# A change to a kernel

A Trainium2 kernel in Tile for eight cores. Each change is traced through the code before it is run; then its result is given, and at the end why.

## The inputs

From the reference program:

~~~python
kernel_name = 'mk_prb_d1_jaxref_r4_c1c510'
~~~

The reference program's inputs, by name, type and shape, before any split over the cores:

~~~text
L0_attn_x: bfloat16 [4, 512, 512]
L0_attn_ln1_g: bfloat16 [512]
L0_attn_ln1_b: bfloat16 [512]
L0_attn_ln2_g: bfloat16 [512]
L0_attn_ln2_b: bfloat16 [512]
L0_attn_tm_g: bfloat16 [512]
L0_attn_tm_b: bfloat16 [512]
L0_attn_time_decay: bfloat16 [512]
L0_attn_time_first: bfloat16 [512]
L0_attn_Wk: bfloat16 [512, 512]
L0_attn_Wv: bfloat16 [512, 512]
L0_attn_Wr: bfloat16 [512, 512]
L0_attn_Wo: bfloat16 [512, 512]
L0_attn_bo: bfloat16 [512]
L0_attn_cm_g: bfloat16 [512]
L0_attn_cm_b: bfloat16 [512]
L0_attn_Wck: bfloat16 [512, 2048]
L0_attn_Wcv: bfloat16 [2048, 512]
L0_attn_Wcr: bfloat16 [512, 512]
L0_ffn_Wq: bfloat16 [512, 512]
L0_ffn_Wk: bfloat16 [512, 512]
L0_ffn_Wv: bfloat16 [512, 512]
L0_ffn_Wo: bfloat16 [512, 512]
L0_ffn_w_ln1: bfloat16 [512]
L0_ffn_w_ln2: bfloat16 [512]
L0_ffn_Wr: bfloat16 [8, 512]
L0_ffn_Wg: bfloat16 [8, 1024, 512]
L0_ffn_Wu: bfloat16 [8, 1024, 512]
L0_ffn_Wd: bfloat16 [8, 512, 1024]
~~~

## The kernel

This version passes the check below.

~~~python
import numpy as np
import concourse.bass as bass
from concourse import mybir
from concourse.masks import make_identity
F32 = mybir.dt.float32
BF = mybir.dt.bfloat16
HF = mybir.dt.float16
ACT = mybir.ActivationFunctionType
OP = mybir.AluOpType
AX = mybir.AxisListType.X
GROUPS = [list(range(8))]
H = 512
CAP = 96
NJ = CAP // 16
EC = 8 * CAP
NEG = -30000.0
def input_shard_spec():
    return {"L0_attn_x": (("core_a", "core_b"), None, None)}
def kernel(tc, ins, outs):
    nc = tc.nc
    from contextlib import ExitStack
    with ExitStack() as ctx:
        _body(tc, nc, ins, outs, ctx)
def _body(tc, nc, ins, outs, ctx):
    wp = ctx.enter_context(tc.sbuf_pool(name="wp", bufs=1))
    wk = ctx.enter_context(tc.sbuf_pool(name="wk", bufs=2))
    pp = ctx.enter_context(tc.psum_pool(name="pp", bufs=1))
    def T(shape, dt, name, tag=None):
        return wp.tile(shape, dt, name=name, tag=tag or name)
    def W(shape, dt, tag, bufs=2):
        return wk.tile(shape, dt, name=tag, tag=tag, bufs=bufs)
    def PS(shape=None, dt=F32, tag="pm"):
        return pp.tile(shape or [128, 512], dt, name=tag, tag=tag, bufs=2)
    def PF(shape=None, dt=F32):
        return PS(shape, dt, "pf")
    def PA():
        return pp.tile([128, 2, 512], F32, name="pa", tag="pa", bufs=2)
    def evac(eng, out, in_, scale=None, bias=None):
        if eng == "A":
            nc.scalar.activation(
                out=out, in_=in_, func=ACT.Identity if (bias is not None) else ACT.Copy,
                scale=1.0 if scale is None else scale, **({"bias": bias} if bias is not None else {}),
            )
        elif scale is None and bias is None:
            nc.vector.tensor_copy(out=out, in_=in_)
        elif bias is None:
            nc.vector.tensor_scalar(out=out, in0=in_, scalar1=scale, scalar2=None, op0=OP.mult)
        else:
            nc.vector.tensor_scalar(out=out, in0=in_, scalar1=scale, scalar2=bias, op0=OP.mult, op1=OP.add)
    blocks = []
    def open_block():
        blocks.append(tc.block(schedule_with_timeline_sim=True))
        blocks[-1].__enter__()
    def close_block():
        blocks.pop().__exit__(None, None, None)
    ENG = [mybir.EngineType.PE, mybir.EngineType.Activation, mybir.EngineType.DVE, mybir.EngineType.Pool, mybir.EngineType.SP]
    open_block()
    x_in = ins["L0_attn_x"]
    x_t = T([128, 4, H], BF, "x_t")
    for i in range(2):
        nc.sync.dma_start(out=x_t[:, 2 * i:2 * i + 2, :], in_=x_in[0, i * 256:(i + 1) * 256, :].rearrange("(t p) f -> p t f", p=128))
    pid_v = nc.vector.partition_id()
    ev_v = nc.s_assert_within(nc.vector.snap((pid_v // 2) * 2), 0, 6)
    half_v = nc.vector.snap(pid_v % 2)
    peer_v = nc.s_assert_within(nc.vector.snap(ev_v + 1 - half_v), 0, 7)
    own_v = nc.s_assert_within(nc.vector.snap(half_v * 256), 0, 256)
    oth_v = nc.s_assert_within(nc.vector.snap((1 - half_v) * 256), 0, 256)
    own2_v = nc.s_assert_within(nc.vector.snap(half_v * 2), 0, 2)
    pid_a = nc.scalar.partition_id()
    own2_a = nc.s_assert_within(nc.scalar.snap((pid_a % 2) * 2), 0, 2)
    pid_sp = nc.sync.partition_id()
    half_sp = nc.sync.snap(pid_sp % 2)
    own_off = nc.sync.snap(half_sp * 256)
    oth_off = nc.sync.snap((1 - half_sp) * 256)
    wqkvT = T([128, 3, 4, 256], BF, "wqkvT")
    for i, n in enumerate(("Wk", "Wq", "Wv")):
        nc.sync.dma_start_transpose(out=wqkvT[:, i], in_=ins["L0_ffn_" + n][bass.ds(own_off, 256), :])
    def behind(ld, after):
        if after is not None:
            tc.add_manual_dep(ld.ins, after.ins.name, mybir.DependencyInfo(mybir.DependencyClass.Sync, mybir.DependencyReason.DATA),
                              reason="keep the DMA queues free for the exchange")
    def load_w(name, k0, nk, cols, tag, after=None):
        t = T([128, nk, cols], BF, "w_%s_%d" % (name, k0), tag)
        behind(nc.sync.dma_start(out=t[:], in_=ins[name][k0 * 128:(k0 + nk) * 128, :].rearrange("(k p) f -> p k f", p=128)), after)
        return t
    rows = np.zeros((8, 128, 4), np.float32)
    for r in range(8):
        rows[r, :, 1] = float(r % 2)
        rows[r, :, 2] = 256.0 * (1 - r % 2)
    tab = nc.inline_tensor(rows)
    percore = T([128, 4], F32, "percore")
    hflag, decb = percore[:, 1:2], percore[:, 2:3]
    warm = T([1, 1], F32, "warm")
    nc.vector.memset(warm[:], 0.0)
    nc.scalar.activation(out=warm[:], in_=warm[:], func=ACT.Exp)
    vr1 = T([4, 128], BF, "vr1")
    nc.scalar.dma_start(out=vr1[:], in_=ins["L0_ffn_w_ln1"][:].rearrange("(c p) -> c p", p=128))
    nc.scalar.dma_start(out=percore[:], in_=tab[bass.ds(pid_a, 1), :, :].rearrange("o p f -> (o p) f"))
    def bcast_load(name, after=None):
        t = T([128, H], BF, "b_" + name)
        behind(nc.sync.dma_start(out=t[:], in_=ins[name][None, :].to_broadcast([128, H])), after)
        return t
    vec_names = ["L0_ffn_w_ln2", "L0_attn_tm_g", "L0_attn_tm_b", "L0_attn_cm_g", "L0_attn_cm_b", "L0_attn_time_first", "L0_attn_time_decay"]
    vrow = T([28, 128], BF, "vrow")
    for i, n in enumerate(vec_names):
        nc.scalar.dma_start(out=vrow[4 * i:4 * i + 4, :], in_=ins[n][:].rearrange("(c p) -> c p", p=128))
    wr_n = T([8, H], BF, "wr_n")
    nc.scalar.dma_start(out=wr_n[:], in_=ins["L0_ffn_Wr"][:, :])
    ln1g, ln1b = bcast_load("L0_attn_ln1_g"), bcast_load("L0_attn_ln1_b")
    woT = T([128, 4, H], BF, "woT")
    pe_sp = bass.ds(pid_sp, 1)
    wgT = T([128, 4, 1024], BF, "wgT")
    wuT = T([128, 4, 1024], BF, "wuT")
    wdT = T([128, 8, H], BF, "wdT")
    for i, off in enumerate((own_off, oth_off)):
        nc.sync.dma_start_transpose(out=woT[:, 2 * i:2 * i + 2, :], in_=ins["L0_ffn_Wo"][:, bass.ds(off, 256)])
    nc.sync.dma_start_transpose(out=wgT[:], in_=ins["L0_ffn_Wg"][pe_sp, :, :].rearrange("o t f -> (o t) f"))
    nc.sync.dma_start_transpose(out=wuT[:], in_=ins["L0_ffn_Wu"][pe_sp, :, :].rearrange("o t f -> (o t) f"))
    nc.sync.dma_start_transpose(out=wdT[:], in_=ins["L0_ffn_Wd"][pe_sp, :, :].rearrange("o t f -> (o t) f"))
    rwv = load_w("L0_attn_Wv", 0, 4, 512, "rwv")
    rwo = load_w("L0_attn_Wo", 0, 4, 512, "rwo")
    bo_r = T([1, H], BF, "bo_r")
    nc.sync.dma_start(out=bo_r[:], in_=ins["L0_attn_bo"][None, :])
    ident = T([128, 128], BF, "ident")
    make_identity(nc, ident[:])
    mhalf = T([128, 4], F32, "mhalf")
    nc.gpsimd.memset(mhalf[:], -0.5)
    wsrc = T([128, 512], BF, "wsrc")
    nc.vector.memset(wsrc[:], 0.0)
    def pe_warm(n, src, pool):
        ps = pool()
        for _ in range(n):
            nc.tensor.matmul(ps[:], src[:, 0:128], src[:, 0:512], start=True, stop=True)
    pe_warm(13, wsrc, PF)
    def stats(src_ap, mv_ap):
        st = W([128, 6], F32, "bnst", 4)
        nc.vector.bn_stats(out=st[:], in_=src_ap)
        nc.vector.bn_aggr(out=mv_ap, in_=st[:])
    def rstd(out, var, eps, n=1):
        t = W([128, 4], F32, "rst", 4)
        nc.gpsimd.tensor_scalar(out=t[:, 0:n], in0=var, scalar1=1.0, scalar2=eps, op0=OP.mult, op1=OP.add)
        nc.gpsimd.tensor_tensor(out=out, in0=t[:, 0:n], in1=mhalf[:, 0:n], op=OP.pow)
    I32 = mybir.dt.int32
    def rstd_v(out, var, eps, n):
        x = W([128, 2], F32, "nx", 2)
        y = W([128, 2], F32, "ny", 2)
        z = W([128, 2], F32, "nz", 2)
        x, y, z = x[:, 0:n], y[:, 0:n], z[:, 0:n]
        nc.vector.tensor_scalar(out=x, in0=var, scalar1=1.0, scalar2=eps, op0=OP.mult, op1=OP.add)
        nc.vector.tensor_scalar(out=z.bitcast(I32), in0=x.bitcast(I32), scalar1=1, scalar2=None, op0=OP.logical_shift_right)
        nc.vector.tensor_scalar(out=y.bitcast(I32), in0=z.bitcast(I32), scalar1=-1, scalar2=0x5F3759DF, op0=OP.mult, op1=OP.add)
        for it in range(2):
            nc.vector.scalar_tensor_tensor(out=z, in0=y, scalar=-0.5, in1=x, op0=OP.mult, op1=OP.mult)
            nc.vector.tensor_tensor(out=z, in0=z, in1=y, op=OP.mult)
            nc.vector.scalar_tensor_tensor(out=out if it else y, in0=z, scalar=1.5, in1=y, op0=OP.add, op1=OP.mult)
    mv0 = T([128, 4, 5], F32, "mv0")
    ah = T([128, 4, H], BF, "ah")
    def chain(out, var, e2, n):
        t = W([128, 4], F32, "rst", 4)
        nc.gpsimd.tensor_scalar(out=t[:, 0:n], in0=var, scalar1=1.0 + e2, scalar2=e2 * 1e-5, op0=OP.mult, op1=OP.add)
        nc.gpsimd.tensor_tensor(out=out, in0=t[:, 0:n], in1=mhalf[:, 0:n], op=OP.pow)
    for t0 in (0, 2):
        for t in (t0, t0 + 1):
            stats(x_t[:, t, :], mv0[:, t, 0:2])
        chain(mv0[:, t0:t0 + 2, 4], mv0[:, t0:t0 + 2, 1], 1e-5, 2)
    for t in range(4):
        nc.vector.tensor_scalar(out=ah[:, t, :], in0=x_t[:, t, :], scalar1=mv0[:, t, 0:1], scalar2=mv0[:, t, 4:5],
                                op0=OP.subtract, op1=OP.mult)
    rstd(mv0[:, :, 2], mv0[:, :, 1], 1e-5, 4)
    chain(mv0[:, :, 3], mv0[:, :, 1], 1e-12, 4)
    mvo = T([128, 2, 5], F32, "mvo")
    nc.vector.tensor_copy(out=mvo[:], in_=mv0[:, bass.ds(own2_v, 2), :])
    m01 = T([128, 128], BF, "m01")
    nc.gpsimd.memset(m01[:], 1.0)
    nc.gpsimd.affine_select(out=m01[:], in_=m01[:], compare_op=OP.is_ge, fill=0.0, base=0, pattern=[[1, 128]], channel_multiplier=-1)
    tri = T([128, 128], BF, "tri")
    nc.gpsimd.memset(tri[:], 0.0)
    nc.gpsimd.affine_select(out=tri[:], in_=tri[:], compare_op=OP.is_ge, fill=1.0, base=0, pattern=[[-1, 128]], channel_multiplier=1)
    ones = T([128, 128], BF, "ones")
    nc.gpsimd.memset(ones[:], 1.0)
    tio = T([128, 256], F32, "tio")
    nc.gpsimd.iota(tio[:], pattern=[[-1, 256]], base=255, channel_multiplier=0, allow_small_or_imprecise_dtypes=True)
    iop = T([128, CAP, 8], BF, "iop")
    nc.gpsimd.iota(iop[:], pattern=[[1, CAP], [0, 8]], base=0, channel_multiplier=0, allow_small_or_imprecise_dtypes=True)
    ident16 = T([128, 128], HF, "ident16")
    nc.gpsimd.tensor_copy(out=ident16[:], in_=ident[:])
    ps = PS([128, 4], BF)
    nc.tensor.transpose(ps[:], vr1[:], ident[0:4, 0:4])
    w1v = T([128, 4], F32, "w1v")
    nc.vector.tensor_copy(out=w1v[:], in_=ps[:])
    pe_warm(3, wsrc, PF)
    ahT = T([128, 4, H], BF, "ahT")
    for t0 in range(0, 4, 2):
        ps = PS([128, 4, 256], BF)
        for t in range(2):
            if t0 + t:
                pe_warm(2, wsrc, PF)
            for c in range(4):
                nc.tensor.transpose(ps[:, c, t * 128:(t + 1) * 128], ah[:, t0 + t, c * 128:(c + 1) * 128], ident[:])
        for c in range(4):
            evac(("VVVA" if t0 == 0 else "VAVA")[c], ahT[:, c, t0 * 128:(t0 + 2) * 128], ps[:, c, :], scale=w1v[:, c:c + 1])
    vt_ps = PF([128, 28], BF)
    nc.tensor.transpose(vt_ps[:], vrow[:], ident[0:28, 0:28])
    vec = T([128, 7, 4], F32, "vec")
    nc.vector.tensor_copy(out=vec[:].rearrange("p a b -> p (a b)"), in_=vt_ps[:])
    w2v, tmg, tmb, cmg, cmb, tfv, tdv = [vec[:, i, :] for i in range(7)]
    omtf = T([128, 4], F32, "omtf")
    nc.gpsimd.tensor_scalar(out=omtf[:], in0=tfv, scalar1=-1.0, scalar2=1.0, op0=OP.mult, op1=OP.add)
    kT = T([128, 2, H], BF, "kT")
    qT = T([128, 2, H], BF, "qT")
    vv = T([128, 4, 8, 33], BF, "vv")
    nc.gpsimd.memset(vv[:, :, :, 32:33], 1.0)
    def qk_proj(c, pool):
        for m, dst in ((0, kT), (1, qT)):
            ps = pool()
            for k in range(4):
                nc.tensor.matmul(ps[:], wqkvT[:, m, k, c * 128:(c + 1) * 128], ahT[:, k, :], start=k == 0, stop=k == 3)
            evac("AV"[m], dst[:, c, :], ps[:])
    def v_proj(t0):
        ps = PF([128, 2, 256])
        for t in range(2):
            for k in range(4):
                nc.tensor.matmul(ps[:, t, :], ahT[:, k, (t0 + t) * 128:(t0 + t + 1) * 128], wqkvT[:, 2, k, :], start=k == 0, stop=k == 3)
        evac("V", vv[:, t0:t0 + 2, :, 0:32], ps[:].rearrange("p t (h d) -> p t h d", d=32))
    hN = T([128, 4, 256], BF, "hN")
    scale = 32.0 ** -0.5
    mm = nc.tensor.matmul
    SK = dict(skip_group_check=True)
    rcs = T([128, 4, 4, 2, 1], F32, "rcs")
    def attn_scores(ul, kq, qq):
        pt = {}
        for kbs in ((0,), (1, 3), (2,)):
            pa = PA()
            spans = []
            o = 0
            for kb in kbs:
                spans.append((kb, o))
                o += 512 - kb * 128
            for j in range(2):
                g = 32 * (2 * ul + j)
                for n, (kb, o0) in enumerate(spans):
                    w = 512 - kb * 128
                    mm(pa[:, j, o0:o0 + w], kq(g, kb * 128, kb * 128 + 128), qq(g, kb * 128, 512), start=n == 0,
                       stop=n == len(spans) - 1, **SK)
            p = W([128, 2, o], BF, "p%d" % kbs[0], 2)
            nc.scalar.activation(out=p[:], in_=pa[:, :, 0:o], func=ACT.Exp, scale=scale)
            for kb, o0 in spans:
                pt[kb] = (p, o0)
                nc.vector.tensor_tensor(out=p[:, :, o0:o0 + 128], in0=p[:, :, o0:o0 + 128],
                                        in1=m01[:].unsqueeze(1).to_broadcast([128, 2, 128]), op=OP.mult)
        return pt
    def attn_av(pt, vh, rc, hn):
        ou = PS([128, 4, 2, 33])
        first = True
        for j in range(2):
            for qt in range(4):
                for kb in range(qt + 1):
                    p, o0 = pt[kb]
                    a = o0 + (qt - kb) * 128
                    mm(ou[:, qt, j, :], p[:, j, a:a + 128], vh(kb, j), start=first, stop=kb == qt, **SK)
                    first = False
        nc.vector.reciprocal(out=rc, in_=ou[:, :, :, 32:33])
        nc.vector.tensor_tensor(out=hn.rearrange("p q (h d) -> p q h d", d=32),
                                in0=ou[:, :, :, 0:32], in1=rc.to_broadcast([128, 4, 2, 32]), op=OP.mult)
    def scores(u):
        c = u // 2
        return attn_scores(u % 2, lambda g, a, b: kT[g:g + 32, c, a:b], lambda g, a, b: qT[g:g + 32, c, a:b])
    def av(u, pt):
        attn_av(pt, lambda kb, j: vv[:, kb, 2 * u + j, :], rcs[:, u], hN[:, :, u * 64:(u + 1) * 64])
    kq_dram = nc.dram_tensor("kq_scratch", [2, 256, H], BF)
    def exact_attention():
        maskw = T([128, 896], BF, "maskw")
        nc.gpsimd.memset(maskw[:], 0.0)
        nc.gpsimd.affine_select(out=maskw[:], in_=maskw[:], compare_op=OP.is_ge, fill=NEG, base=384, pattern=[[-1, 896]], channel_multiplier=1)
        for m, src in ((0, kT), (1, qT)):
            nc.sync.dma_start(out=kq_dram[m].rearrange("(c p) t -> p c t", p=128), in_=src[:])
        with tc.For_i(0, 8) as h:
            kqh = W([32, 2, H], BF, "p0", 2)
            nc.sync.dma_start(out=kqh[:], in_=kq_dram[:, bass.ds(h * 32, 32), :].rearrange("m p t -> p m t"))
            vh = W([128, 4, 32], BF, "tm", 2)
            nc.vector.tensor_copy(out=vh[:], in_=vv[:, :, bass.ds(h, 1), 0:32].rearrange("p k o d -> p k (o d)"))
            with tc.For_i(0, 4) as qt:
                qh = W([32, 128], BF, "aff", 2)
                nc.vector.tensor_copy(out=qh[:], in_=kqh[:, 1, bass.ds(qt * 128, 128)])
                ps = PF()
                mm(ps[:], qh[:], kqh[:, 0, :], start=True, stop=True)
                sc = W([128, H], F32, "p1", 2)
                nc.vector.tensor_tensor(out=sc[:], in0=ps[:], in1=maskw[:, bass.ds(384 - qt * 128, 512)], op=OP.add)
                st = W([128, 4], F32, "rst", 4)
                nc.vector.tensor_reduce(out=st[:, 0:1], in_=sc[:], axis=AX, op=OP.max)
                nc.vector.tensor_scalar(out=st[:, 1:2], in0=st[:, 0:1], scalar1=-scale, scalar2=None, op0=OP.mult)
                pr = W([128, H], BF, "p2", 2)
                nc.scalar.activation(out=pr[:], in_=sc[:], func=ACT.Exp, scale=scale, bias=st[:, 1:2], accum_out=st[:, 2:3])
                nc.vector.reciprocal(out=st[:, 3:4], in_=st[:, 2:3])
                ps = PF([128, H], BF)
                for kb in range(4):
                    nc.tensor.transpose(ps[:, kb * 128:(kb + 1) * 128], pr[:, kb * 128:(kb + 1) * 128], ident[:])
                prT = W([128, H], BF, "p2", 2)
                nc.vector.tensor_copy(out=prT[:], in_=ps[:])
                ps = PS([128, 32])
                for kb in range(4):
                    mm(ps[:], prT[:, kb * 128:(kb + 1) * 128], vh[:, kb, :], start=kb == 0, stop=kb == 3)
                nc.vector.tensor_scalar(out=hN[:, bass.ds(qt, 1), bass.ds(h * 32, 32)].rearrange("p o d -> p (o d)"), in0=ps[:],
                                        scalar1=st[:, 3:4], scalar2=None, op0=OP.mult)
    qk_proj(0, PS)
    pt0 = scores(0)
    v_proj(0)
    v_proj(2)
    av(0, pt0)
    pt1 = scores(1)
    av(1, pt1)
    qk_proj(1, PF)
    for u in (2, 3):
        av(u, scores(u))
    okc = T([128, 32], F32, "okc")
    okd = T([128, 32], F32, "okd")
    cnt = T([128, 1], F32, "cnt")
    cntb = T([128, 1], BF, "cntb")
    flag = T([1, 1], mybir.dt.int32, "flag")
    rcf = rcs[:].rearrange("p a b c d -> p (a b c d)")
    nc.vector.tensor_scalar(out=okc[:], in0=rcf, scalar1=1e-30, scalar2=None, op0=OP.is_ge)
    nc.vector.scalar_tensor_tensor(out=okd[:], in0=rcf, scalar=1e30, in1=okc[:], op0=OP.is_le, op1=OP.mult, accum_out=cnt[:])
    nc.vector.tensor_copy(out=cntb[:], in_=cnt[:])
    ps = PS([1, 1])
    nc.tensor.matmul(ps[:], cntb[:], ones[:, 0:1], start=True, stop=True)
    nc.vector.tensor_copy(out=flag[:], in_=ps[:])
    wrT = T([128, 4, 8], BF, "wrT")
    ps = PF([128, 4, 8], BF)
    for k in range(4):
        nc.tensor.transpose(ps[:, k, :], wr_n[:, k * 128:(k + 1) * 128], ident[0:8, 0:8])
    for k in range(4):
        evac("V", wrT[:, k, :], ps[:, k, :], scale=w2v[:, k:k + 1])
    def affine_ln(src, mean, rs, g, b, dst):
        t = W([128, H], HF, "aff", 2)
        nc.gpsimd.tensor_scalar(out=t[:], in0=src, scalar1=mean, scalar2=rs, op0=OP.subtract, op1=OP.mult)
        nc.vector.tensor_tensor(out=t[:], in0=t[:], in1=g[:], op=OP.mult)
        nc.vector.tensor_tensor(out=t[:], in0=t[:], in1=b[:], op=OP.add)
        mv = W([128, 2], F32, "affmv", 2)
        stats(t[:], mv[:])
        rr = W([128, 1], F32, "affr", 2)
        rstd(rr[:], mv[:, 1:2], 1e-12)
        nc.vector.tensor_scalar(out=dst, in0=t[:], scalar1=mv[:, 0:1], scalar2=rr[:], op0=OP.subtract, op1=OP.mult)
    def to_chan(src, dst, g, b, engs):
        for c in range(4):
            ps = PF([128, 256], HF)
            for t in range(2):
                nc.tensor.transpose(ps[:, t * 128:(t + 1) * 128], src[:, t, c * 128:(c + 1) * 128], ident16[:])
            evac(engs[c], dst[:, c, 1:257], ps[:], scale=g[:, c:c + 1], bias=b[:, c:c + 1])
    x_own = T([128, 2, H], BF, "x_own")
    nc.scalar.copy(out=x_own[:], in_=x_t[:, bass.ds(own2_a, 2), :])
    xlh = T([128, 2, H], HF, "xlh")
    for t in range(2):
        affine_ln(x_own[:, t, :], mvo[:, t, 0:1], mvo[:, t, 3:4], ln1g, ln1b, xlh[:, t, :])
    xn = T([128, 2, H], BF, "xn")
    for t in range(2):
        nc.gpsimd.tensor_scalar(out=xn[:, t, :], in0=x_own[:, t, :], scalar1=mvo[:, t, 0:1], scalar2=mvo[:, t, 2:3],
                                op0=OP.subtract, op1=OP.mult)
    xlT = T([128, 4, 257], HF, "xlT")
    to_chan(xlh, xlT, tmg, tmb, "VVVV")
    hpay = T([128, 512], BF, "hpay")
    okv = nc.values_load(flag[0:1, 0:1], engines=ENG, min_val=0, max_val=4096)
    close_block()
    with tc.If(okv < 4096, preferred_fallthrough_block=False):
        exact_attention()
    open_block()
    hT = T([128, 4, 256], BF, "hT")
    for c in range(2):
        ps = PS([128, H], BF)
        for t in range(4):
            nc.tensor.transpose(ps[:, t * 128:(t + 1) * 128], hN[:, t, c * 128:(c + 1) * 128], ident[:])
        nc.vector.tensor_copy(out=hpay[:, c * 256:(c + 1) * 256], in_=ps[:, bass.ds(oth_v, 256)])
        nc.vector.tensor_copy(out=hT[:, c, :], in_=ps[:, bass.ds(own_v, 256)])
    hrec = T([128, 8, 512], BF, "hrec")
    with tc.collective(replica_groups=GROUPS, shared_outs=[hrec[:]], sems=1, stream="moe") as cc:
        inc = cc.remote_dma_broadcast_einops(hrec[:], hpay[:],
                                             remote_sem=cc.sems[0], repeat="R p f -> S p R f")
        cc.wait_inc(cc.sems[0], inc, acquire=[hrec[:]])
    decbias = T([128, 4], F32, "decbias")
    nc.vector.tensor_scalar(out=decbias[:], in0=tdv, scalar1=decb, scalar2=None, op0=OP.mult)
    dec = T([128, 4, 256], HF, "dec")
    for c in range(4):
        nc.scalar.activation(out=dec[:, c, :], in_=tio[:], func=ACT.Exp, scale=tdv[:, c:c + 1], bias=decbias[:, c:c + 1])
    pay1 = T([128, 8], F32, "pay1")
    for c in range(4):
        ps = PF([128, 256])
        for k in range(4):
            nc.tensor.matmul(ps[:], rwv[:, k, c * 128:(c + 1) * 128], xlT[:, k, 1:257], start=k == 0, stop=k == 3)
        jk = W([128, 256], F32, "jk", 1)
        nc.vector.scalar_tensor_tensor(out=jk[:], in0=ps[:], scalar=1.0, in1=dec[:, c, :], op0=OP.mult, op1=OP.mult,
                                       accum_out=pay1[:, c:c + 1])
    nc.vector.tensor_copy(out=pay1[:, 4:8], in_=xlT[:, :, 256])
    rec1 = T([128, 8, 8], F32, "rec1")
    with tc.collective(replica_groups=GROUPS, shared_outs=[rec1[:]], sems=1, stream="rwkv") as cc:
        inc = cc.remote_dma_broadcast_einops(rec1[:], pay1[:], remote_sem=cc.sems[0], repeat="R p f -> S p R f")
        cc.wait_inc(cc.sems[0], inc, acquire=[rec1[:]])
    h_arrived = nc.vector.tensor_copy(out=hT[:, 2:4, :], in_=hrec[:, bass.ds(peer_v, 1), :].rearrange("p o (c t) -> p (o c) t", c=2))
    pair1 = T([128, 2, 8], F32, "pair1")
    p1_arrived = nc.vector.tensor_copy(out=pair1[:], in_=rec1[:, bass.ds(ev_v, 2), :])
    rwr = load_w("L0_attn_Wr", 0, 4, 512, "rwr", p1_arrived)
    ln2g, ln2b = bcast_load("L0_attn_ln2_g", p1_arrived), bcast_load("L0_attn_ln2_b", p1_arrived)
    wck = [load_w("L0_attn_Wck", 0, 2, 2048, "wck0", p1_arrived)]
    wck.append(load_w("L0_attn_Wck", 2, 2, 2048, "wck1", p1_arrived))
    wcr = load_w("L0_attn_Wcr", 0, 4, 512, "wcr", p1_arrived)
    xp = T([128, 2, H], BF, "xp")
    ssq = T([128, 2], F32, "ssq")
    r2 = T([128, 2], F32, "r2")
    xr = T([128, 2, H], BF, "xr")
    xpT = T([128, 4, 256], BF, "xpT", "qT")
    for t in range(2):
        ps = PS()
        for k in range(4):
            nc.tensor.matmul(ps[:], hT[:, k, t * 128:(t + 1) * 128], woT[:, k, :], start=k == 0, stop=k == 3)
        nc.vector.tensor_tensor(out=xp[:, t, :], in0=ps[:], in1=xn[:, t, :], op=OP.add)
        junk = W([128, H], BF, "p2", 2)
        nc.scalar.activation(out=junk[:], in_=xp[:, t, :], func=ACT.Square, accum_out=ssq[:, t:t + 1])
    t2s = T([128, 2], F32, "t2s")
    nc.gpsimd.tensor_scalar(out=t2s[:], in0=ssq[:], scalar1=1.0 / H, scalar2=1e-5, op0=OP.mult, op1=OP.add)
    nc.gpsimd.tensor_tensor(out=r2[:], in0=t2s[:], in1=mhalf[:, 0:2], op=OP.pow)
    for c0 in range(0, 4, 2):
        ps = PS([128, 2, 256], BF)
        for c in range(2):
            for t in range(2):
                nc.tensor.transpose(ps[:, c, t * 128:(t + 1) * 128], xp[:, t, (c0 + c) * 128:(c0 + c + 1) * 128], ident[:])
        evac("V" if c0 else "A", xpT[:, c0:c0 + 2, :], ps[:])
    lg = PS([128, 2, 8])
    for t in range(2):
        for k in range(4):
            nc.tensor.matmul(lg[:, t, :], xpT[:, k, t * 128:(t + 1) * 128], wrT[:, k, :], start=k == 0, stop=k == 3)
    pe_warm(6, xpT[:].rearrange("p c t -> p (c t)"), PF)
    lgs = T([128, 2, 8], F32, "lgs")
    nc.vector.tensor_tensor(out=lgs[:], in0=lg[:], in1=r2[:].unsqueeze(2).to_broadcast([128, 2, 8]), op=OP.mult)
    for t in range(2):
        nc.vector.tensor_scalar(out=xr[:, t, :], in0=xp[:, t, :], scalar1=r2[:, t:t + 1], scalar2=None, op0=OP.mult)
    top = T([128, 2, 8], F32, "top")
    for t in range(2):
        nc.vector.max(out=top[:, t, :], in_=lgs[:, t, :])
    mask = T([128, 2, 8], BF, "mask")
    cw = T([128, 2, 8], F32, "cw")
    ntop = T([128, 2], F32, "ntop")
    den = T([128, 2], F32, "den")
    nc.vector.tensor_tensor(out=mask[:], in0=lgs[:], in1=top[:, :, 1:2].to_broadcast([128, 2, 8]), op=OP.is_ge)
    posp = PS([128, 2, 8])
    nc.tensor.matmul(posp[:, 0, :], tri[:], mask[:, 0, :], start=True, stop=True)
    nc.tensor.matmul(posp[:, 1, :], tri[:], mask[:, 1, :], start=True, stop=False)
    nc.tensor.matmul(posp[:, 1, :], ones[:], mask[:, 0, :], start=False, stop=True)
    posm = T([128, 2, 8], F32, "posm")
    nc.vector.tensor_scalar(out=posm[:], in0=mask[:], scalar1=-1000.0, scalar2=1000.0, op0=OP.mult, op1=OP.add)
    nc.vector.tensor_tensor(out=posm[:], in0=posm[:], in1=posp[:], op=OP.add)
    posb = T([128, 2, 8], BF, "posb")
    nc.vector.tensor_copy(out=posb[:], in_=posm[:])
    dsp = T([128, 2, CAP, 8], BF, "dsp")
    for t in range(2):
        nc.vector.tensor_tensor(out=dsp[:, t], in0=iop[:], in1=posb[:, t, :].unsqueeze(1).to_broadcast([128, CAP, 8]), op=OP.is_equal)
    xs = T([128, 8, 4, CAP], BF, "xs")
    xe = T([128, 8, 4, CAP], BF, "xe")
    for k in range(4):
        pa = PA()
        for s in range(2):
            for t in range(2):
                nc.tensor.matmul(pa[:, s, 0:4 * CAP], xr[:, t, k * 128:(k + 1) * 128], dsp[:, t, s * CAP // 2:(s + 1) * CAP // 2, :], start=t == 0, stop=t == 1)
        evac("A" if k % 2 else "V", xs[:, :, k, :].rearrange("p e (s i) -> p s e i", s=2), pa[:, :, 0:4 * CAP].rearrange("p s (i e) -> p s e i", e=8),
             scale=w2v[:, k:k + 1])
    with tc.collective(replica_groups=GROUPS, shared_outs=[xe[:]], sems=1, stream="moe") as cc:
        inc = cc.remote_dma_broadcast_einops(xe[:].rearrange("p s k i -> p s (k i)"), xs[:].rearrange("p s k i -> p s (k i)"),
                                             remote_sem=cc.sems[0], rearrange="R p S f -> S p R f")
        cc.wait_inc(cc.sems[0], inc, acquire=[xe[:]])
    ovf = T([128, 2, 8], F32, "ovf")
    ocn = T([128, 1], F32, "ocn")
    ocb = T([128, 1], BF, "ocb")
    oflag = T([1, 1], mybir.dt.int32, "oflag")
    nc.vector.tensor_scalar(out=ovf[:], in0=posm[:], scalar1=CAP - 0.5, scalar2=None, op0=OP.is_ge)
    nc.vector.scalar_tensor_tensor(out=ovf[:], in0=posm[:], scalar=500.0, in1=ovf[:], op0=OP.is_le, op1=OP.mult, accum_out=ocn[:])
    nc.vector.tensor_copy(out=ocb[:], in_=ocn[:])
    ps = PS([1, 1])
    nc.tensor.matmul(ps[:], ocb[:], ones[:, 0:1], start=True, stop=True)
    nc.vector.tensor_copy(out=oflag[:], in_=ps[:])
    nc.vector.tensor_scalar(out=ntop[:], in0=top[:, :, 0], scalar1=-1.0, scalar2=None, op0=OP.mult)
    for t in range(2):
        nc.scalar.activation(out=cw[:, t, :], in_=lgs[:, t, :], func=ACT.Exp, bias=ntop[:, t:t + 1])
    nc.vector.tensor_tensor(out=cw[:], in0=cw[:], in1=mask[:], op=OP.mult)
    nc.vector.tensor_reduce(out=den[:], in_=cw[:], axis=AX, op=OP.add)
    nc.vector.reciprocal(out=den[:], in_=den[:])
    nc.vector.tensor_tensor(out=cw[:], in0=cw[:], in1=den[:].unsqueeze(2).to_broadcast([128, 2, 8]), op=OP.mult)
    nc.vector.tensor_tensor(out=ovf[:], in0=ovf[:], in1=cw[:], op=OP.mult)
    close_block()
    open_block()
    base = T([128, 2, H], F32, "base")
    for t in range(2):
        nc.gpsimd.tensor_tensor(out=base[:, t, :], in0=x_own[:, t, :], in1=xp[:, t, :], op=OP.add)
    vmx = T([128, 4], F32, "vmx")
    nc.vector.tensor_tensor(out=vmx[:], in0=pair1[:, 0, 0:4], in1=pair1[:, 1, 0:4], op=OP.add)
    vmb = T([128, 4, 128], BF, "vmb")
    nc.vector.tensor_copy(out=vmb[:], in_=vmx[:].unsqueeze(2).to_broadcast([128, 4, 128]))
    nc.vector.tensor_scalar(out=xlT[:, :, 0], in0=pair1[:, 0, 4:8], scalar1=hflag, scalar2=None, op0=OP.mult)
    mixT = T([128, 4, 256], HF, "mixT")
    for c in range(4):
        tm = W([128, 256], HF, "tm", 2)
        nc.vector.tensor_scalar(out=tm[:], in0=xlT[:, c, 0:256], scalar1=omtf[:, c:c + 1], scalar2=None, op0=OP.mult)
        nc.vector.scalar_tensor_tensor(out=mixT[:, c, :], in0=xlT[:, c, 1:257], scalar=tfv[:, c:c + 1], in1=tm[:], op0=OP.mult, op1=OP.add)
    ups = PF()
    for k in range(4):
        nc.tensor.matmul(ups[:], vmb[:, k, :], rwo[:, k, :], start=k == 0, stop=False)
    nc.tensor.matmul(ups[:], ones[0:1, :], bo_r[:], start=False, stop=True)
    uh = T([128, H], HF, "uh")
    evac("A", uh[:], ups[:], scale=0.5)
    x2 = T([128, 2, H], HF, "x2")
    xch = T([128, 2, H], HF, "xch", "kT")
    mvx = T([128, 2, 2], F32, "mvx")
    mvy = T([128, 2, 2], F32, "mvy")
    rsx = T([128, 2], F32, "rsx")
    rsy = T([128, 2], F32, "rsy")
    affx = T([128, 2, H], HF, "affx", "xlh2")
    for t in range(2):
        ps = PF()
        for k in range(4):
            nc.tensor.matmul(ps[:], mixT[:, k, t * 128:(t + 1) * 128], rwr[:, k, :], start=k == 0, stop=k == 3)
        th = W([128, H], BF, "th", 2)
        nc.scalar.activation(out=th[:], in_=ps[:], func=ACT.Tanh, scale=0.5)
        tmp = W([128, H], HF, "tmpx", 2)
        nc.vector.scalar_tensor_tensor(out=tmp[:], in0=th[:], scalar=1.0, in1=uh[:], op0=OP.add, op1=OP.mult)
        nc.vector.tensor_tensor(out=x2[:, t, :], in0=tmp[:], in1=xn[:, t, :], op=OP.add)
        stats(x2[:, t, :], mvx[:, t, :])
    rstd_v(rsx[:], mvx[:, :, 1], 1e-12, 2)
    ov = nc.values_load(oflag[0:1, 0:1], engines=ENG, min_val=0, max_val=4096)
    close_block()
    with tc.If(ov > 0, preferred_fallthrough_block=False):
        wgf, wuf = ins["L0_ffn_Wg"], ins["L0_ffn_Wu"]
        with tc.For_i(0, 8) as e:
            with tc.For_i(0, 8) as ic:
                gu = W([128, 2, H], BF, "p0", 2)
                dn = W([128, 4, 128], BF, "p2", 2)
                nc.sync.dma_start(out=gu[:, 0, :], in_=wgf[bass.ds(e, 1), bass.ds(ic * 128, 128), :].rearrange("o p f -> p (o f)"))
                nc.sync.dma_start(out=gu[:, 1, :], in_=wuf[bass.ds(e, 1), bass.ds(ic * 128, 128), :].rearrange("o p f -> p (o f)"))
                nc.sync.dma_start(out=dn[:], in_=ins["L0_ffn_Wd"][bass.ds(e, 1), :, bass.ds(ic * 128, 128)].rearrange("o (t p) f -> p (o t) f", p=128))
                ps = PF([128, 4, 256], BF)
                for k in range(4):
                    for m in range(2):
                        nc.tensor.transpose(ps[:, k, m * 128:(m + 1) * 128], gu[:, m, k * 128:(k + 1) * 128], ident[:])
                guT = W([128, 4, 256], BF, "p1", 2)
                for k in range(4):
                    evac("V", guT[:, k, :], ps[:, k, :], scale=w2v[:, k:k + 1])
                ps = PF([128, H], BF)
                for k in range(4):
                    nc.tensor.transpose(ps[:, k * 128:(k + 1) * 128], dn[:, k, :], ident[:])
                dnT = W([128, H], BF, "th", 2)
                evac("V", dnT[:], ps[:])
                for t in range(2):
                    ps = PS([128, 256])
                    for k in range(4):
                        nc.tensor.matmul(ps[:], xpT[:, k, t * 128:(t + 1) * 128], guT[:, k, :], start=k == 0, stop=k == 3)
                    sg = W([128, 128], BF, "aff", 2)
                    nc.scalar.activation(out=sg[:], in_=ps[:, 0:128], func=ACT.Silu, scale=r2[:, t:t + 1])
                    av = W([128, 128], BF, "tm", 2)
                    nc.vector.scalar_tensor_tensor(out=av[:], in0=ps[:, 128:256], scalar=r2[:, t:t + 1], in1=sg[:], op0=OP.mult, op1=OP.mult)
                    ps = PF([128, 128], BF)
                    nc.tensor.transpose(ps[:], av[:], ident[:])
                    aT = W([128, 128], BF, "fin", 4)
                    evac("V", aT[:], ps[:])
                    ps = PS()
                    nc.tensor.matmul(ps[:], aT[:], dnT[:], start=True, stop=True)
                    nc.vector.scalar_tensor_tensor(out=base[:, t, :], in0=ps[:], scalar=ovf[:, t, bass.ds(e, 1)], in1=base[:, t, :], op0=OP.mult, op1=OP.add)
    open_block()
    xe_arrived = nc.gpsimd.tensor_copy(out=warm[:], in_=xe[0:1, 0, 0, 0:1])
    wcv = [load_w("L0_attn_Wcv", 4 * i, 4, 512, ("wcv0", "wcv1", "ahT", "ah")[i], xe_arrived) for i in range(4)]
    for t in range(2):
        a = affx[:, t, :]
        nc.vector.tensor_scalar(out=a, in0=x2[:, t, :], scalar1=mvx[:, t, 0:1], scalar2=rsx[:, t:t + 1], op0=OP.subtract, op1=OP.mult)
        nc.vector.tensor_tensor(out=a, in0=a, in1=ln2g[:], op=OP.mult)
        nc.vector.tensor_tensor(out=a, in0=a, in1=ln2b[:], op=OP.add)
        stats(a, mvy[:, t, :])
    rstd_v(rsy[:], mvy[:, :, 1], 1e-12, 2)
    for t in range(2):
        nc.vector.tensor_scalar(out=xch[:, t, :], in0=affx[:, t, :], scalar1=mvy[:, t, 0:1], scalar2=rsy[:, t:t + 1], op0=OP.subtract, op1=OP.mult)
        nc.gpsimd.tensor_tensor(out=base[:, t, :], in0=base[:, t, :], in1=x2[:, t, :], op=OP.add)
    xcT = T([128, 4, 257], HF, "xcT")
    to_chan(xch, xcT, cmg, cmb, "VAVA")
    pay2 = T([128, 4], HF, "pay2")
    nc.vector.tensor_copy(out=pay2[:], in_=xcT[:, :, 256])
    rec2 = T([128, 8, 4], HF, "rec2")
    with tc.collective(replica_groups=GROUPS, shared_outs=[rec2[:]], sems=1, stream="rwkv") as cc:
        inc = cc.remote_dma_broadcast_einops(rec2[:], pay2[:], remote_sem=cc.sems[0], repeat="R p f -> S p R f")
        cc.wait_inc(cc.sems[0], inc, acquire=[rec2[:]])
    nc.vector.tensor_scalar(out=xcT[:, :, 0], in0=rec2[:, bass.ds(ev_v, 1), :].rearrange("p o f -> p (o f)"),
                            scalar1=hflag, scalar2=None, op0=OP.mult)
    cwT = T([128, 2, NJ, 128], BF, "cwT")
    for t in range(2):
        dw = W([128, NJ, 8, 16], BF, "dw", 1)
        nc.vector.tensor_tensor(out=dw[:].rearrange("p j e i -> p j i e"), in0=dsp[:, t].rearrange("p (j i) e -> p j i e", i=16),
                                in1=cw[:, t, :].unsqueeze(1).unsqueeze(1).to_broadcast([128, NJ, 16, 8]), op=OP.mult)
        ps = PF([128, NJ, 128], BF)
        for j in range(NJ):
            nc.tensor.transpose(ps[:, j, :], dw[:, j].rearrange("p e i -> p (e i)"), ident[:])
        evac("V", cwT[:, t], ps[:])
    actT = [T([128, 4, EC], BF, "actT0", "wqkvT"), T([128, 4, EC], BF, "actT1")]
    HN = EC // 2
    for it in range(8):
        hg = PA()
        hu = PA()
        for (dst, w) in ((hg, wgT), (hu, wuT)):
            for k in range(4):
                for s in range(2):
                    nc.tensor.matmul(dst[:, s, 0:HN], w[:, k, it * 128:(it + 1) * 128], xe[:, :, k, :].rearrange("p r (j i) -> p j r i", i=16)[:, s * (NJ // 2):(s + 1) * (NJ // 2)],
                                     start=k == 0, stop=k == 3)
        sg = W([128, 2, HN], BF, "p1", 2)
        nc.scalar.activation(out=sg[:], in_=hg[:, :, 0:HN], func=ACT.Silu)
        nc.vector.tensor_tensor(out=actT[it // 4][:, it % 4, :].rearrange("p (s n) -> p s n", s=2), in0=hu[:, :, 0:HN], in1=sg[:], op=OP.mult)
    out = outs[0]
    yr = []
    ys = T([128, 2, NJ, 256], BF, "ys", "xs")
    for n in range(2):
        y = T([128, NJ, 256], BF, "yr%d" % n)
        for j in range(NJ):
            ps = PS([128, 256])
            for it in range(8):
                nc.tensor.matmul(ps[:], actT[it // 4][:, it % 4, j * 128:(j + 1) * 128], wdT[:, it, n * 256:(n + 1) * 256], start=it == 0, stop=it == 7)
            evac("A" if j % 2 else "V", ys[:, n, j, :], ps[:])
        with tc.collective(replica_groups=GROUPS, shared_outs=[y[:]], sems=1, stream="moe") as cc:
            inc = cc.remote_dma_broadcast_einops(y[:].rearrange("p j f -> p (j f)"), ys[:, n].rearrange("p j f -> p (j f)"),
                                                 remote_sem=cc.sems[0], rearrange="R (S i) f -> S (R i) f")
            cc.wait_inc(cc.sems[0], inc, acquire=[y[:]])
        yr.append(y)
    kcT = T([128, 16, 256], BF, "kcT", "hrec")
    for f0 in range(0, 16, 2):
        ps = PF([128, 2, 256])
        for f in range(2):
            for k in range(4):
                nc.tensor.matmul(ps[:, f, :], wck[k // 2][:, k % 2, (f0 + f) * 128:(f0 + f + 1) * 128], xcT[:, k, 0:256],
                                 start=k == 0, stop=k == 3)
        kr = W([128, 2, 256], BF, "kr", 2)
        nc.scalar.activation(out=kr[:], in_=ps[:], func=ACT.Relu)
        nc.vector.tensor_tensor(out=kcT[:, f0:f0 + 2, :], in0=kr[:], in1=kr[:], op=OP.mult)
    for n in range(2):
        for t in range(2):
            fs = slice(n * 256, (n + 1) * 256)
            ps = PF([128, 2, 256])
            for k in range(4):
                nc.tensor.matmul(ps[:, 0, :], xcT[:, k, 1 + t * 128:129 + t * 128], wcr[:, k, fs], start=k == 0, stop=k == 3)
            th = W([128, 256], BF, "th2", 2)
            nc.scalar.activation(out=th[:], in_=ps[:, 0, :], func=ACT.Tanh, scale=0.5)
            for f in range(16):
                nc.tensor.matmul(ps[:, 1, :], kcT[:, f, t * 128:(t + 1) * 128], wcv[f // 4][:, f % 4, fs], start=f == 0, stop=f == 15)
            rv = W([128, 256], F32, "p0", 2)
            nc.vector.scalar_tensor_tensor(out=rv[:], in0=th[:], scalar=1.0, in1=ps[:, 1, :], op0=OP.add, op1=OP.mult)
            nc.vector.scalar_tensor_tensor(out=base[:, t, fs], in0=rv[:], scalar=0.5, in1=base[:, t, fs], op0=OP.mult, op1=OP.add)
            pn = 2 * t + n
            ps = PS([128, 256])
            for j in range(NJ):
                nc.tensor.matmul(ps[:], cwT[:, t, j, :], yr[n][:, j, :], start=j == 0, stop=j == NJ - 1)
            fin = W([128, 256], BF, "fin", 4)
            nc.vector.tensor_tensor(out=fin[:], in0=ps[:], in1=base[:, t, fs], op=OP.add)
            every = T([128, 8, 256], BF, "every%d" % pn, ("woT", "x_t", "rwv", "woT")[pn])
            with tc.collective(replica_groups=GROUPS, shared_outs=[every[:]], sems=1, stream="moe") as cc:
                inc = cc.remote_dma_broadcast_einops(every[:], fin[:], remote_sem=cc.sems[0], repeat="R p f -> S p R f")
                cc.wait_inc(cc.sems[0], inc, acquire=[every[:]])
            for b in range(4):
                nc.sync.dma_start(out=out[b, :, fs].rearrange("(r t p) f -> t p r f", t=2, p=128)[t], in_=every[:, 2 * b:2 * b + 2, :])
    close_block()
~~~

## The check

Each version is built for the chip and then run in the instruction-level simulator with its race detector on. The run must end, and the outputs must be finite and agree with the reference within bounds. A version can fail by a data race, a semaphore race, a deadlock, NaN or inf, wrong values, a read of memory that it has not written, or a refusal by the build. The simulator fills memory that was never written with NaN and refuses most reads of bytes that still belong to an earlier tile. Tile gives a tile its slot at its first write; tiles of one tag take their slots in the order in which the code first writes them, while other ready work may be reordered; a deadlock over slots is found when the kernel is built. The race detector takes semaphore waits and drains, with what follows from them, as order. Queue order serves between TensorE's matmuls and transposes, except in the row-tile case below; on another engine it does not order a compute instruction's write after an earlier compute instruction's read, whatever the distance. It also counts as data races, when nothing orders them, two engines on one PSUM bank and 32-partition quadrant, reads included; two matmuls from different row tiles of one tiling mode into one bank and quadrant; and two Pool instructions in which different Q7 cores both read or both write the same 16 partitions, the cores being counted from each operand's start partition. A wait on an engine's compute instruction covers its earlier compute instructions. Most reads of SBUF or PSUM bytes last written under another tensor's name are refused, padding included.

## Change 1, to the kernel above

~~~diff
--- before.py
+++ after.py
@@ -67,7 +67,7 @@
     oth_v = nc.s_assert_within(nc.vector.snap((1 - half_v) * 256), 0, 256)
     own2_v = nc.s_assert_within(nc.vector.snap(half_v * 2), 0, 2)
     pid_a = nc.scalar.partition_id()
-    own2_a = nc.s_assert_within(nc.scalar.snap((pid_a % 2) * 2), 0, 2)
+    own2_g = nc.s_assert_within(nc.gpsimd.snap((nc.gpsimd.partition_id() % 2) * 2), 0, 2)
     pid_sp = nc.sync.partition_id()
     half_sp = nc.sync.snap(pid_sp % 2)
     own_off = nc.sync.snap(half_sp * 256)
@@ -75,6 +75,8 @@
     wqkvT = T([128, 3, 4, 256], BF, "wqkvT")
     for i, n in enumerate(("Wk", "Wq", "Wv")):
         nc.sync.dma_start_transpose(out=wqkvT[:, i], in_=ins["L0_ffn_" + n][bass.ds(own_off, 256), :])
+    x_own = T([128, 2, H], BF, "x_own")
+    nc.sync.dma_start(out=x_own[:], in_=x_in[0, bass.ds(own_off, 256), :].rearrange("(t p) f -> p t f", p=128))
     def behind(ld, after):
         if after is not None:
             tc.add_manual_dep(ld.ins, after.ins.name, mybir.DependencyInfo(mybir.DependencyClass.Sync, mybir.DependencyReason.DATA),
@@ -169,7 +171,7 @@
     rstd(mv0[:, :, 2], mv0[:, :, 1], 1e-5, 4)
     chain(mv0[:, :, 3], mv0[:, :, 1], 1e-12, 4)
     mvo = T([128, 2, 5], F32, "mvo")
-    nc.vector.tensor_copy(out=mvo[:], in_=mv0[:, bass.ds(own2_v, 2), :])
+    nc.gpsimd.tensor_copy(out=mvo[:], in_=mv0[:, bass.ds(own2_g, 2), :])
     m01 = T([128, 128], BF, "m01")
     nc.gpsimd.memset(m01[:], 1.0)
     nc.gpsimd.affine_select(out=m01[:], in_=m01[:], compare_op=OP.is_ge, fill=0.0, base=0, pattern=[[1, 128]], channel_multiplier=-1)
@@ -194,7 +196,7 @@
         ps = PS([128, 4, 256], BF)
         for t in range(2):
             if t0 + t:
-                pe_warm(2, wsrc, PF)
+                pe_warm(1, wsrc, PF)
             for c in range(4):
                 nc.tensor.transpose(ps[:, c, t * 128:(t + 1) * 128], ah[:, t0 + t, c * 128:(c + 1) * 128], ident[:])
         for c in range(4):
@@ -268,6 +270,17 @@
     def av(u, pt):
         attn_av(pt, lambda kb, j: vv[:, kb, 2 * u + j, :], rcs[:, u], hN[:, :, u * 64:(u + 1) * 64])
     kq_dram = nc.dram_tensor("kq_scratch", [2, 256, H], BF)
+    hT = T([128, 4, 256], BF, "hT")
+    hpay = T([128, 512], BF, "hpay")
+    def heads_out():
+        pss = [PS([128, H], BF) for _ in range(2)]
+        for c in range(2):
+            for t in range(4):
+                nc.tensor.transpose(pss[c][:, t * 128:(t + 1) * 128], hN[:, t, c * 128:(c + 1) * 128], ident[:])
+        for c in range(2):
+            nc.vector.tensor_copy(out=hpay[:, c * 256:(c + 1) * 256], in_=pss[c][:, bass.ds(oth_v, 256)])
+        for c in range(2):
+            nc.vector.tensor_copy(out=hT[:, c, :], in_=pss[c][:, bass.ds(own_v, 256)])
     def exact_attention():
         maskw = T([128, 896], BF, "maskw")
         nc.gpsimd.memset(maskw[:], 0.0)
@@ -303,15 +316,14 @@
                 nc.vector.tensor_scalar(out=hN[:, bass.ds(qt, 1), bass.ds(h * 32, 32)].rearrange("p o d -> p (o d)"), in0=ps[:],
                                         scalar1=st[:, 3:4], scalar2=None, op0=OP.mult)
     qk_proj(0, PS)
-    pt0 = scores(0)
+    pts = [scores(0)]
     v_proj(0)
     v_proj(2)
-    av(0, pt0)
-    pt1 = scores(1)
-    av(1, pt1)
     qk_proj(1, PF)
-    for u in (2, 3):
-        av(u, scores(u))
+    for u in range(1, 4):
+        pts.append(scores(u))
+        av(u - 1, pts[u - 1])
+    av(3, pts[3])
     okc = T([128, 32], F32, "okc")
     okd = T([128, 32], F32, "okd")
     cnt = T([128, 1], F32, "cnt")
@@ -324,6 +336,7 @@
     ps = PS([1, 1])
     nc.tensor.matmul(ps[:], cntb[:], ones[:, 0:1], start=True, stop=True)
     nc.vector.tensor_copy(out=flag[:], in_=ps[:])
+    heads_out()
     wrT = T([128, 4, 8], BF, "wrT")
     ps = PF([128, 4, 8], BF)
     for k in range(4):
@@ -346,8 +359,6 @@
             for t in range(2):
                 nc.tensor.transpose(ps[:, t * 128:(t + 1) * 128], src[:, t, c * 128:(c + 1) * 128], ident16[:])
             evac(engs[c], dst[:, c, 1:257], ps[:], scale=g[:, c:c + 1], bias=b[:, c:c + 1])
-    x_own = T([128, 2, H], BF, "x_own")
-    nc.scalar.copy(out=x_own[:], in_=x_t[:, bass.ds(own2_a, 2), :])
     xlh = T([128, 2, H], HF, "xlh")
     for t in range(2):
         affine_ln(x_own[:, t, :], mvo[:, t, 0:1], mvo[:, t, 3:4], ln1g, ln1b, xlh[:, t, :])
@@ -362,14 +373,8 @@
     close_block()
     with tc.If(okv < 4096, preferred_fallthrough_block=False):
         exact_attention()
+        heads_out()
     open_block()
-    hT = T([128, 4, 256], BF, "hT")
-    for c in range(2):
-        ps = PS([128, H], BF)
-        for t in range(4):
-            nc.tensor.transpose(ps[:, t * 128:(t + 1) * 128], hN[:, t, c * 128:(c + 1) * 128], ident[:])
-        nc.vector.tensor_copy(out=hpay[:, c * 256:(c + 1) * 256], in_=ps[:, bass.ds(oth_v, 256)])
-        nc.vector.tensor_copy(out=hT[:, c, :], in_=ps[:, bass.ds(own_v, 256)])
     hrec = T([128, 8, 512], BF, "hrec")
     with tc.collective(replica_groups=GROUPS, shared_outs=[hrec[:]], sems=1, stream="moe") as cc:
         inc = cc.remote_dma_broadcast_einops(hrec[:], hpay[:],
~~~

### Trace

1. The hunks, in order.
 - Registers: `own2_a` (Activation) goes and `own2_g` (Pool register, range 0 to 2) comes.
 - `x_own` [128,2,512] BF is now filled by a sync DMA from `x_in` at row `own_off`.
 - `mvo` copy moves from the Vector engine to Pool, indexed by `own2_g`.
 - `pe_warm(2, ...)` becomes `pe_warm(1, ...)` in the `ahT` loop, tag "pf".
 - New `hT`, `hpay` (pool wp, one slot per tag) and a function `heads_out` that takes two "pm" tiles.
 - Attention order: `qk_proj(1, PF)` earlier, `scores(u)` ahead of `av(u - 1)`; tags p0, p1, p2, pa, pm, pf.
 - `heads_out()` is called after `flag`.
 - The old `x_own` tile and its scalar copy are removed.
 - `heads_out()` is called inside the `tc.If`; the old `hT` and its transpose loop after the If are removed.

2. Registers. Does anything still use `own2_a`? Its one reader was `nc.scalar.copy(out=x_own[:], in_=x_t[:, bass.ds(own2_a, 2), :])`, which is removed. `pid_a` stays for the `tab` load. `own2_v` has no reader left, which leaves only an idle snap. Closed.

3. `x_own` by DMA. For core 0, `own_off` = 0, giving rows 0..255; for core 1 it is 256, giving rows 256..511. `"(t p) f -> p t f"` puts row 128t+p at [p, t]. The old source was `x_t` slots 0,1 or 2,3, which held rows `i*256 + t*128 + p`: the same rows. The destination is SBUF with dim 0 as the partition, dtype BF on both sides as in the `x_t` load, so no cast is needed on the SP queue. `own_off` is an SP register and the DMA is on SP. The input is read-only DRAM. The readers `affine_ln`, `xn` and `base` come after this write, under the same tile. It sits beside transposes on the same queue; the Trainium skill's DMA page says a transpose next to ordinary DMAs needs nothing. Closed.

4. `mvo` on Pool. Both sides are SBUF, F32, [128,2,5]; `own2_g` is at most 2, so the slice ends at 4 of 4. Who writes the columns? `stats` on Vector fills 0:2, while `rstd` and `chain` on Pool fill 2, 3 and 4, all before the copy in code order. All operands start at partition 0 with 128 partitions, so each Q7 core meets only its own 16 partitions. Tile supplies the semaphore from Vector. Closed.

5. `pe_warm(1, wsrc, PF)`. One matmul with `start=True, stop=True` still writes the tile; nobody reads it. Closed.

6. Attention slots. Each `scores(u)` takes one p0, one p1 and one p2 tile, two slots each.
 - u=0: slot 0.
 - Loop u=1: `scores(1)` takes slot 1, then `av(0, pts[0])` frees slot 0.
 - u=2: `scores(2)` waits for the release by `av(0)`, whose inputs are already written; then `av(1)`.
 - u=3: `scores(3)` waits for `av(1)`; then `av(2)`, and `av(3)` after the loop.
 No tile waits on an instruction later in the code. `scores(2)` reads `kT[.., 1, ..]`, written by `qk_proj(1, PF)` ahead of the loop. `v_proj(0)` and `v_proj(2)` precede the first `av`. The "pa" tiles are each consumed by their own exp. Closed.

7. PSUM in `heads_out`. Two "pm" tiles of [128,512] BF are 1024 bytes each, one bank each. "pm" has two slots. Is a third needed at once? The preceding `PS([1, 1])` is released by the copy to `flag`, and `wrT` uses "pf". Bank total: pm 2, pf 2, pa 2×2 = 8 of 8, unchanged. Transposes into `pss[1]` while Vector reads `pss[0]` are in different banks. Outputs are BF as the input is. `oth_v` is at most 256, and 256+256 = 512 stays in bounds. Closed.

8. `hT` and `hpay` as names. `heads_out` refers to `hpay` and `hT` as free names of `_body`, so each call uses whatever the name is bound to at that time. Is either name bound again? The old `hT = T(...)` after `open_block()` is in the removed lines. The old `hpay` line stood between `to_chan(xlh, xlT, tmg, tmb, "VVVV")` and `okv = ...`. The hunk at 346 ends at the start of the `xlh` code, and the next starts at 362 with `close_block()`. The shift is 359−346 = +13; two lines fewer gives +11; 373−362 = +11. Nothing was deleted between them, so `hpay = T([128, 512], BF, "hpay")` still stands there, after the first `heads_out()` call.

9. Following the two tiles. Call the early one A and the late one B, both with tag "hpay", in a pool with bufs=1.
 - First `heads_out()`: Vector writes A's columns 0:256 and 256:512.
 - Then the name is bound to B.
 - `exact_attention()` and the second `heads_out()` are inside `tc.If(okv < 4096, ...)`; that call writes B.
 - After the If, `cc.remote_dma_broadcast_einops(hrec[:], hpay[:], ...)` reads B.
 B's only writes are thus in the conditional body. A is never read.

10. Is the branch taken? `okc` and `okd` cover 32 reciprocals per partition. With ordinary values each lies between 1e-30 and 1e30, so `cnt` = 32, exact in bf16, and the matmul with `ones` gives 32×128 = 4096. `okv < 4096` is then false and the body is skipped. The drawn data is not printed, but this branch is the fallback for overflowing softmax sums, so skipping is the expected path.

11. What does the broadcast meet? With one slot for the tag, B has A's address. The bytes there were last written under tile A, and the check refuses most reads of bytes last written under another tensor's name. Could the build stop it earlier? B does have a traced write (in the If), so it gets a slot, and neither tile needs the slot while the other waits: A's accessors are all before B's first write. No cycle forms. The numbers in the slot would happen to be right, so wrong values are not the likely sign. An ordering gap between Vector's writes of A and the send is conceivable, since dependencies are kept per tile, but the ownership refusal comes at that same read.

12. `hT` by contrast: one tile only, first written in the first `heads_out()`, perhaps rewritten in the If, then `h_arrived` writes `hT[:, 2:4, :]`. The `hT` matmuls find all four k planes written. Closed.

13. Space: `x_own`, `hT` and `hpay` keep their tags and sizes, so wp does not grow.

14. Weighing. The DMA, Pool copy, reordered attention and PSUM use all hold. The leftover rebinding of `hpay` makes the first exchange send a tile that is written only in a skipped branch, on every schedule. The forecast is a refused read of bytes belonging to the earlier `hpay` tile at the first "moe" broadcast.

Verdict before the run: it reads memory that it has not written, or goes out of bounds (chance of passing: 8 in 100).

### Result

The version read memory that it had not written, or went out of bounds.

~~~text
concourse.bass_interp.WorkerFailure: Worker process crashed during simulation: 1 (exit code 1), 2 (exit code 1), 3 (exit code 1), 4 (exit code 1), 5 (exit code 1), 6 (exit code 1), 8 (exit code 1)
Worker 1 raised RuntimeError: Attempt to read data for sbuf tensor hpay_586 (id: 85) accessed memory that's potentially conflicting with
- hpay_283 (line 29, id: 53)
(The other workers' errors are in this exception's `raised`, and on stderr.)
~~~

## Trying a fix

Steps 8 to 11 found it: hpay_586 (id: 85) is late tile B, and hpay_283 (id: 53) is early tile A. Line 29 is the return in T, shared by both. Deleting the second binding leaves one tile for both heads_out calls and the send.

~~~diff
--- before.py
+++ after.py
@@ -369,5 +369,4 @@
     xlT = T([128, 4, 257], HF, "xlT")
     to_chan(xlh, xlT, tmg, tmb, "VVVV")
-    hpay = T([128, 512], BF, "hpay")
     okv = nc.values_load(flag[0:1, 0:1], engines=ENG, min_val=0, max_val=4096)
     close_block()
~~~

The broadcast then reads the tile that the first heads_out fills whether or not the branch runs, and Tile sees Vector's writes before the send. The tag keeps its one slot of 1024 bytes per partition, so space is unchanged. hT already works as a single tile in the same way. What could remain is a fault hidden behind the refused read, in the reordered attention or the Pool copy to mvo; their operands and slots show none. Chance of passing: 90 in 100.

The patched version passed the check.

The pass confirms that one `hpay` tile serves the first `heads_out` call and the broadcast, and that the reordered attention, `x_own` load and Pool copy to `mvo` hide no second fault that this check finds; the patched version was not run on a chip. The patch cures the fault, adds no wait beyond the real dependence, and gives up nothing of the change. No run tested each hunk alone.

## Why change 1 failed

The check decides the case: it refuses most reads of bytes last written under another tensor's name, this broadcast's included, even where the values are the intended ones. Before the change there was one `hpay` tile, and the transpose loop after the If filled it on every path before the broadcast, so the skipped arm did not matter.

On a chip the shared slot would hold the right bytes; whether the send is ordered after the Vector copies through the slot release is not shown, so harm there is unclear and not run.

The trace in hindsight. The forecast was right. Step 8 decided it: the hunk offsets showed that the late `hpay` line survived, and steps 9 and 11 followed it to the send. Step 10 rested on data that is not printed; the refused read fits a skipped arm on the core that worker 1 ran, since a taken arm would have written the late tile. The run also bears out step 11 on the build: the kernel was built and simulated, with no deadlock over slots. The ordering gap raised in step 11 is not settled by the message; the patched version, with one tile, does not have it.

To carry over. When a tile's allocation is moved earlier so that a helper can write it, check that the old allocation is gone: a leftover one of the same name rebinds the variable, and later reads go to a tile written only in a conditional arm.
